# A change to a kernel

A Trainium2 kernel in raw Bass. Each change is traced through the code before it is run; then its result is given, and at the end why.

## The inputs

From the reference program:

~~~python
kernel_name = 'mk_early_fusion_d4_tok_img1024_r4_73052e'
~~~

The reference program's inputs, by name, type and shape:

~~~text
x: float32 [32, 3, 96, 96]
txt: float32 [32, 77, 256]
L0_tok_W: float32 [256, 768]
L0_tok_b: float32 [256]
L0_tok_cls_token: float32 [1, 1, 256]
L0_tok_pos_embedding: float32 [1, 37, 256]
L0_attn_Wq: float32 [256, 256]
L0_attn_Wk: float32 [256, 256]
L0_attn_Wv: float32 [256, 256]
L0_attn_Wp: float32 [256, 256]
L0_attn_bp: float32 [256]
L0_attn_Wr: float32 [16, 16, 128]
L0_attn_br: float32 [16, 128]
L0_ffn_gate_w: float32 [8, 256]
L0_ffn_gate_b: float32 [8]
L0_ffn_expert_bias: float32 [8]
L0_ffn_w1: float32 [8, 256, 1024]
L0_ffn_b1: float32 [8, 1024]
L0_ffn_w2: float32 [8, 1024, 256]
L0_ffn_b2: float32 [8, 256]
L1_attn_w_q: float32 [256, 256]
L1_attn_s_q: float32 []
L1_attn_b_q: float32 [256]
L1_attn_w_k: float32 [256, 256]
L1_attn_s_k: float32 []
L1_attn_b_k: float32 [256]
L1_attn_w_v: float32 [256, 256]
L1_attn_s_v: float32 []
L1_attn_b_v: float32 [256]
L1_attn_w_o: float32 [256, 256]
L1_attn_s_o: float32 []
L1_attn_b_o: float32 [256]
L1_ffn_attn_norm_w: float32 [256]
L1_ffn_ffn_norm_w: float32 [256]
L1_ffn_wq: float32 [256, 256]
L1_ffn_wk: float32 [64, 256]
L1_ffn_wv: float32 [64, 256]
L1_ffn_wo: float32 [256, 256]
L1_ffn_gate_w: float32 [8, 256]
L1_ffn_expert_w: float32 [8, 256, 256]
L2_attn_Wq: float32 [256, 256]
L2_attn_Wf: float32 [256, 256]
L2_attn_Wi: float32 [256, 256]
L2_attn_Wo: float32 [256, 256]
L2_ffn_w_gate: float32 [1024, 256]
L2_ffn_w_up: float32 [1024, 256]
L2_ffn_w_down: float32 [256, 1024]
L3_attn_Wq: float32 [256, 256]
L3_attn_Wk: float32 [256, 256]
L3_attn_Wv: float32 [256, 256]
L3_attn_Wo: float32 [256, 256]
L3_attn_lambda_q1: float32 [8]
L3_attn_lambda_k1: float32 [8]
L3_attn_lambda_q2: float32 [8]
L3_attn_lambda_k2: float32 [8]
L3_attn_subln_w: float32 [16]
L3_ffn_gate_w: float32 [8, 256]
L3_ffn_w1: float32 [8, 256, 256]
L3_ffn_w2: float32 [8, 256, 256]
~~~

## The kernel

This version passes the check below. Parts that the changes do not touch are left out, as marked.

~~~python
import math
from contextlib import ExitStack
import numpy as np
import concourse.bass as bass
from concourse import mybir
F32 = mybir.dt.float32
BF16 = mybir.dt.bfloat16
I32 = mybir.dt.int32
ALU = mybir.AluOpType
ACT = mybir.ActivationFunctionType
AX = mybir.AxisListType
P = 128
# ... lines 13 to 17 left out
T = CLS + NTXT
B = 32
# ... lines 20 to 24 left out
H = 16
DH = D // H
# ... lines 27 to 29 left out
BANK = 512
# ... lines 31 to 36 left out
    def after(self, ins):
        ins.then_inc(self.sem, 1)
        self.n += 1
        self.eng.wait_ge(self.sem, self.base + self.n)
    def end(self):
        assert self.per in (0, self.n), (self.per, self.n)
class Core:
# ... lines 44 to 46 left out
        self.moments = self.sb(stack, "moments", [P, B, 2])
        self.rstd = self.sb(stack, "rstd", [P, B])
        self.ident = self.sb(stack, "ident", [P, P])
        self.ones = self.sb(stack, "ones", [P, P])
    def sb(self, stack, name, shape, dt=F32):
        return stack.enter_context(self.nc.sbuf_tensor(name, shape, dt))
    def banks(self, stack, name, n, dt=F32):
        return stack.enter_context(self.nc.psum_tensor(name, [P, n, BANK], dt))
    def sems(self, names, phase):
        made = [self.nc.alloc_semaphore(f"{phase}_{n}") for n in names.split()]
# ... lines 57 to 72 left out
    for n, (src, _) in enumerate(tiles):
# ... lines 74 to 80 left out
    for n, (_, dst) in enumerate(tiles):
# ... lines 82 to 84 left out
    (zero, made) = c.sems("zero made", "const")
    with c.nc.Block() as block:
        @block.vector
        def _(dve):
            dve.memset(c.ones[:], 1.0)
        @block.gpsimd
        def _(pool):
            pool.memset(c.ident[:], 0.0).then_inc(zero, 1)
            pool.wait_ge(zero, 1)
            pool.affine_select(out=c.ident[:], in_=c.ident[:], compare_op=ALU.not_equal, fill=1.0,
                               base=0, pattern=[[-1, P]], channel_multiplier=1).then_inc(made, 1)
            pool.wait_ge(made, 1)
def inverse_deviation(c, eps, ph):
    added, rooted, inverted = c.sems("added rooted inverted", ph + "_rstd")
    with c.nc.Block() as block:
        @block.vector
        def _(dve):
            dve.tensor_scalar(c.rstd[:T, :], c.moments[:T, :, 1], eps, None, ALU.add).then_inc(added, 1)
            dve.wait_ge(rooted, 1)
            dve.reciprocal(c.rstd[:T, :], c.rstd[:T, :]).then_inc(inverted, 1)
            dve.wait_ge(inverted, 1)
        @block.scalar
        def _(act):
            act.wait_ge(added, 1)
            act.activation(c.rstd[:T, :], c.rstd[:T, :], ACT.Sqrt).then_inc(rooted, 1)
# ... lines 110 to 123 left out
            def _(sp):
                sp.dma_start(weight[:], a["tok_w"]).then_inc(fixed_in, 16)
                sp.dma_start(base[:CLS, :], a["tok_pos"]).then_inc(fixed_in, 16)
                sp.dma_start(first[:CLS, :], row(a["tok_b"], CLS)).then_inc(fixed_in, 16)
                sp.wait_ge(fixed_in, 48)
                sp.dma_start(first[0:1, :], a["tok_cls"]).then_inc(cls_in, 16)
                with sp.Fori(0, NG // 2) as i:
                    for u in range(2):
                        sp.wait_ge(summed, 2 * i + u + 1)
                        sp.dma_start(patches[:, u], a["patches"][bass.ds(2 * i + u, 1)].rearrange(
                            "a p k g c -> p (a k) g c")).then_inc(patch_in[u], 16)
            @block.scalar
            def _(act):
                act.dma_start(c.resid[CLS:T, :, :], a["txt"]).then_inc(text_in, 16)
# ... lines 138 to 177 left out
        def _(sp):
            sp.dma_start(out.rearrange("b t d -> t b d"), c.resid[:T, :, :]).then_inc(stored, 16)
            sp.wait_ge(stored, 16)
def normalize(dve, c, z, g, scale=None):
    for j in range(G):
        b = G * g + j
        last = dve.tensor_scalar(z[:T, j, :], c.tile(b), c.mean(b),
                                 c.scale(b) if scale is None else scale[:T, bass.ds(b, 1)],
                                 ALU.subtract, ALU.mult)
    return last
# ... lines 188 to 212 left out
def tile_stats(dve, c, link, six, g):
    return stats(dve, link, six, [(c.tile(G * g + j), flat(c.moments[:T, bass.ds(G * g + j, 1), :]))
                                  for j in range(G)])
NEXT = ("z0", "z1", "q0", "q1", "k0", "k1", "v0", "v1")
LAST = ("o0", "o1", "y0", "y1")
ORDER = ("z0", "z1", "q0", "q1", "k0", "k1", "o0", "o1", "v0", "v1", "y0", "y1")
def steps(part):
    return [x for x in ORDER if not (part == "first" and x in LAST or part == "last" and x in NEXT)]
# ... lines 221 to 226 stand in the diff
TAU_3 = 2 * math.pi - TAU_1 - TAU_2
TAU_IN = 2 * math.pi * (1 - 2.0 ** -22)
def random_feature_attention(c, a):
    nc = c.nc
    inverse_deviation(c, 1e-5, "rff")
    with ExitStack() as st:
        wq, wk, wv, wp = (c.sb(st, f"rff_w{n}", [P, KD, D]) for n in "qkvp")
        wr = c.sb(st, "rff_wr", [P, H, RFF])
# ... lines 235 to 243 left out
        v1 = c.sb(st, "rff_v1", [P, 2, G, H, DH + 1])
# ... lines 245 to 252 left out
        o = c.sb(st, "rff_o", [P, 2, G, D])
# ... lines 254 to 260 stand in the diff
         size_ready, waves_ready, pair_sum, pair_ready, mix_sum, mix_ready, o_ready, link_first, link_pairs,
         link_last) = c.sems(
# ... lines 263 to 268 stand in the diff
            return []
        with nc.Block() as block:
            @block.sync
            def _(sp):
                for w, name in ((wq, "rff_wq"), (wk, "rff_wk"), (wv, "rff_wv"), (wp, "rff_wp"),
                                (br, "rff_br"), (bp, "rff_bp")):
                    sp.dma_start(w[:], a[name]).then_inc(w_in, 16)
                sp.wait_ge(cleared, 1)
# ... lines 277 to 291 stand in the diff
                    if x == "o0":
                        pe.wait_ge(o_ready, g + 1)
                    if x[0] in "zo":
                        src = z if x[0] == "z" else o[:, q]
                        for j in range(G):
                            last = pe.transpose(px[:, 0, j * T:(j + 1) * T], src[:T, j, k * P:(k + 1) * P],
                                                c.ident[:T, :T])
                    elif x[0] in "qk":
                        w = wq if x[0] == "q" else wk
# ... lines 301 to 312 left out
                    last.then_inc(step_sum, 1)
                def angles(g, parity, h):
                    r = H * g + h
                    if not (isinstance(g, int) and r < 2):
                        pe.wait_ge(less_ready, r - 1)
                    for s, src in enumerate((qt, kt)):
                        last = pe.matmul(pp[:, 2 * (h % 2) + s, :N], wr[:, h, :], src[:, parity, h // 8, :],
                                         start=True, stop=True)
                    last.then_inc(angle_sum, 1)
# ... lines 322 to 339 left out
                def group(g, q, part):
                    pe.wait_ge(step_done, first_step(g, part))
                    for h in range(H):
                        if h + 2 < H:
                            angles(g, q, h + 2)
                        elif part != "last":
                            angles(g + 1, 1 - q, h + 2 - H)
# ... lines 347 to 349 left out
                        elif part != "first":
                            mix(g - 1, 1 - q, H - 1)
# ... lines 352 to 362 stand in the diff
                        group(2 * i + 1 + u, (1 + u) % 2, "pairs")
                group(NG - 1, 1, "last")
                mix(NG - 1, 1, H - 1)
                for count, x in enumerate(LAST):
                    step(x, NG - 1, 1, BEFORE_LAST + count)
# ... lines 368 to 375 stand in the diff
                    act.wait_ge(step_sum, count + 1)
                    dst = {"z": zt, "q": qt[:, q], "k": kt[:, q], "o": ot}[x[0]]
                    act.activation(dst[:, k, :], px[:, 0, :N], ACT.Copy).then_inc(step_done, 1)
                def group(g, q, part):
                    for h in range(H):
# ... lines 381 to 390 left out
                        if h:
# ... lines 392 to 398 stand in the diff
                        group(2 * i + 1 + u, (1 + u) % 2, "pairs")
                group(NG - 1, 1, "last")
                for count, x in enumerate(LAST):
# ... lines 402 to 408 stand in the diff
                dve.wait_ge(w_in, 96)
                prep.after(dve.tensor_scalar(turns[:], br[:], 1 / (2 * math.pi), ROUND, ALU.mult, ALU.add))
                prep.after(dve.tensor_scalar(turns[:], turns[:], ROUND, None, ALU.subtract))
                for part in (TAU_1, TAU_2, TAU_3):
                    prep.after(dve.scalar_tensor_tensor(br[:], turns[:], -part, br[:], ALU.mult, ALU.add))
                prep.after(dve.tensor_scalar(br[:], br[:], 1 / (2 * math.pi), None, ALU.mult))
                dve.tensor_scalar(brs[:], br[:], TAU_IN, None, ALU.mult)
                dve.wait_ge(wr_in, 16 * (P // DH))
# ... lines 417 to 423 stand in the diff
                    pair_of = (2 * k, 2 * k + 1)
                    dve.wait_ge(step_sum, count + 1)
                    if x[0] == "v":
                        dve.tensor_copy(v1[:T, parity, 2 * k:2 * k + 2, :, 0:DH],
                                        px[:T, 0, :].rearrange("p (j h d) -> p j h d", j=2, h=H))\
                           .then_inc(step_done, 1)
                        return
                    for j in pair_of:
                        last = dve.tensor_tensor(c.tile(G * g + j), px[:T, 0, j % 2 * D:(j % 2 + 1) * D],
                                                 c.tile(G * g + j), ALU.add)
                    last.then_inc(step_done, 1)
                    dve.wait_ge(step_done, count + 1)
# ... lines 436 to 452 left out
                def group(link, g, q, part):
                    if part != "last":
                        normalize(dve, c, z, g + 1).then_inc(z_ready, 1)
                    for h in range(H):
# ... lines 457 to 464 left out
                        if h >= 1:
# ... lines 466 to 468 left out
                            for x, count in carried(part, h - 1):
                                read(link, x, g - 1 if x in LAST else g + 1, 1 - q, first_step(g, part) + count)
                        elif part != "first":
                            keep_pair(r - 1, H - 1)
# ... lines 473 to 482 stand in the diff
                    for u in range(2):
# ... lines 484 to 493 left out
    def __init__(self, c, st, ph, rows=False):
        self.ph, self.rows = ph, rows
# ... lines 496 to 500 left out
def gather_tokens(c, r, z_of, w_gate, gate_biases, w_norm, a):
    nc = c.nc
    with ExitStack() as st:
        wg = c.sb(st, r.ph + "_wg", [P, KD, E])
        extra = c.sb(st, r.ph + "_extra", [P, 2, E])
        norm = c.sb(st, r.ph + "_norm", [P, KD])
# ... lines 507 to 510 left out
        (w_in, z_ready, zt_sum, zt_ready, copied, logits_sum, logits_ready, link_s) = c.sems(
            "w_in z_ready zt_sum zt_ready copied logits_sum logits_ready link", r.ph + "_gather")
        names = [w_gate] + list(gate_biases) + ([w_norm] if w_norm else [])
        with nc.Block() as block:
            @block.sync
            def _(sp):
                sp.dma_start(wg[:], a[w_gate]).then_inc(w_in, 16)
                for n, name in enumerate(gate_biases):
                    sp.dma_start(extra[:T, n, :], row(a[name], T)).then_inc(w_in, 16)
                if w_norm:
                    sp.dma_start(norm[:], a[w_norm]).then_inc(w_in, 16)
            @block.tensor
            def _(pe):
# ... lines 524 to 526 left out
                with pe.Fori(0, NG // 2) as i:
                    for u in range(2):
                        n = 2 * i + u
                        pe.wait_ge(z_ready, n + 1)
# ... lines 531 to 555 left out
            def _(pool):
                pool.sem_inc(copied, 2)
                with pool.Fori(0, NG // 2) as i:
                    for u in range(2):
                        n = 2 * i + u
                        if r.rows:
                            pool.wait_ge(z_ready, n + 1)
                            pool.tensor_copy(r.z[:T, bass.ds(G * n, G), :], z[:T, u]).then_inc(copied, 1)
                        else:
                            pool.wait_ge(zt_ready, n + 3)
                            pool.tensor_copy(r.zt[:, :, bass.ds(N * n, N)], zt[:, u]).then_inc(copied, 1)
            @block.vector
            def _(dve):
# ... lines 569 to 583 left out
                with dve.Fori(0, NG // 2) as i:
                    for u in range(2):
# ... lines 586 to 588 left out
                        z_of(dve, z[:, u], 2 * i + u).then_inc(z_ready, 1)
# ... lines 590 to 615 left out
def route_first(c, r, d):
    with ExitStack() as st:
# ... lines 618 to 620 left out
        before = c.sb(st, "first_before", [P, E, E])
# ... lines 622 to 629 left out
        (made, link_s, shared, prefixed, zero_made, cleared, slotted, sent) = c.sems(
            "made link shared prefixed zero_made cleared slotted sent", "first")
        with c.nc.Block() as block:
            @block.sync
            def _(sp):
                sp.wait_ge(zero_made, 1)
                sp.dma_start(d.x.rearrange("(p a) f -> p a f", p=P),
                             zero[:].unsqueeze(1).to_broadcast([P, NB * NS, D])).then_inc(cleared, 16)
            @block.gpsimd
            def _(pool):
# ... lines 640 to 646 left out
                pool.wait_ge(cleared, 16)
# ... lines 648 to 653 left out
            def _(pe):
                pe.wait_ge(made, 4)
                pe.wait_ge(shared, 1)
                marks = chosen[:T].rearrange("p b e -> p (b e)")
                pe.matmul(pc[:T, 0, :B * E], earlier[:T, :T], marks, start=True, stop=True)
                pe.matmul(pc[:T, 1, :B * E], c.ones[:T, :T], marks, start=True, stop=True).then_inc(prefixed, 1)
# ... lines 660 to 707 left out
        ph = c.banks(st, "blocks_ph", 4)
        py = c.banks(st, "blocks_py", 2)
# ... lines 710 to 712 left out
        x_in, w_in, y_out = (x_in0, x_in1), (w_in0, w_in1), (y_out0, y_out1)
# ... lines 714 to 797 left out
            def _(pool):
                pool.sem_inc(stored, 2)
                with pool.Fori(0, NB // 2) as i:
                    for u in range(2):
                        k = 2 * i + u
                        pool.wait_ge(y_ready, k + 3)
                        pool.dma_start(y_blocks[bass.ds(k, 1)].rearrange("a p s f -> p (a s) f"),
                                       y[:, u]).then_inc(y_out[u], 16)
                        pool.wait_ge(y_out[u], 16 * (i + 1))
                        pool.sem_inc(stored, 1)
# ... lines 808 to 815 left out
            def _(pool):
                for g in range(NG):
                    if g >= 2:
                        pool.wait_ge(done, g - 1)
                    for j in range(G):
                        pool.indirect_dma_start(y[:T, g % 2, j, :], None, d.y, bass.IndirectOffsetOnAxis(
                            ap=d.slot[:T, G * g + j:G * g + j + 1], axis=0)).then_inc(fetched[g % 2], 16)
            @block.vector
            def _(dve):
                link = Link(dve, link_s)
                for g in range(NG):
                    if g >= 1:
                        dve.wait_ge(done, g)
                    dve.wait_ge(fetched[g % 2], 16 * G * (g // 2 + 1))
                    tiles = c.resid[:T, G * g:G * (g + 1), :]
                    link.after(dve.tensor_tensor(tiles, y[:T, g % 2], tiles, ALU.add))
                    stats(dve, link, six, [(c.resid[:T, G * g + j, :], c.moments[:T, G * g + j, :])
                                           for j in range(G)]).then_inc(done, 1)
def experts(c, r, a, names, nf, func, bias):
# ... lines 835 to 837 left out
    with ExitStack() as st:
# ... lines 839 to 841 left out
        loads = 3 if bias else 2
        inner = c.sb(st, r.ph + "_inner", [P, 2, nf, N])
        ph = c.banks(st, r.ph + "_ph", 4)
        py = c.banks(st, r.ph + "_py", 4)
        (w_in0, w_in1, inner_sum, inner_ready, y_sum, added) = c.sems(
            "w_in0 w_in1 inner_sum inner_ready y_sum added", r.ph + "_experts")
        w_in = (w_in0, w_in1)
        with nc.Block() as block:
            @block.sync
            def _(sp):
                with sp.Fori(0, E // 2) as i:
                    for v in range(2):
                        sp.wait_ge(y_sum, NG * (2 * i + v + 1))
                        sp.dma_start(w1[:, v], a[w1n][bass.ds(2 * i + v, 1)].rearrange(
                            "a p k f -> p (a k) f")).then_inc(w_in[v], 16)
                        if bias:
                            sp.dma_start(b1[:, v], a[bias][bass.ds(2 * i + v, 1)].rearrange(
                                "a p f -> p (a f)")).then_inc(w_in[v], 16)
                        sp.dma_start(w2[:, v], a[w2n][bass.ds(2 * i + v, 1)].rearrange(
                            "a p k f -> p (a k) f")).then_inc(w_in[v], 16)
            @block.tensor
            def _(pe):
                pe.sem_inc(y_sum, 2 * NG)
                with pe.Fori(0, E // 2) as i:
                    for v in range(2):
                        with pe.Fori(0, NG // 2) as q:
                            for u in range(2):
                                n = NG * (2 * i + v) + 2 * q + u
                                if u == 0:
                                    pe.wait_ge(w_in[v], 16 * loads * (i + 1))
# ... lines 872 to 889 left out
            def _(act):
                act.sem_inc(inner_ready, 4)
                with act.Fori(0, E // 2) as i:
                    for v in range(2):
                        with act.Fori(0, NG // 2) as q:
                            for u in range(2):
                                n = NG * (2 * i + v) + 2 * q + u
                                if bias and u == 0:
                                    act.wait_ge(w_in[v], 16 * loads * (i + 1))
# ... lines 899 to 926 left out
            def _(dve):
                dve.sem_inc(done, 1)
                with dve.Fori(0, NG) as g:
                    link = Link(dve, link_s, g, 2)
                    dve.wait_ge(done, g + 1)
                    tile_stats(dve, c, link, six, g).then_inc(done, 1)
                    link.end()
# ... lines 934 to 945 left out
    def __init__(self, ph, dm=DH, kv=H, scale=DH ** -0.5, causal=False, affine=False, norm=None,
                 differential=False, keep=None):
        self.ph, self.dm, self.kv, self.scale, self.causal = ph, dm, kv, scale, causal
        self.affine, self.norm, self.differential, self.keep = affine, norm, differential, keep
# ... lines 950 to 952 left out
def softmax_attention(c, a, s):
    nc = c.nc
    ph, dm = s.ph, s.dm
# ... lines 956 to 959 left out
    with ExitStack() as st:
        wq, wk, wo = (c.sb(st, f"{ph}_w{n}", [P, KD, D]) for n in "qko")
        wv = c.sb(st, ph + "_wv", [P, KD, s.kv * DH])
# ... lines 963 to 966 left out
        norm = c.sb(st, ph + "_norm", [P, KD])
# ... lines 968 to 974 left out
        scale2 = c.sb(st, ph + "_scale2", [P, B])
# ... lines 976 to 981 left out
        v1 = c.sb(st, ph + "_v1", [P, 2, G, s.kv, DH + 1])
# ... lines 983 to 990 left out
        ot = c.sb(st, ph + "_ot", [P, KD, N])
# ... lines 992 to 1006 stand in the diff
            loads += [(factors[:, n:n + 1], row(a[f"{ph}_s{x}"], P)) for n, x in enumerate("qkvo")]
        if s.norm:
            loads += [(norm[:], a[s.norm])]
        if s.differential:
# ... lines 1011 to 1016 stand in the diff
                return [(ORDER[at], steps(part).index(ORDER[at]))]
# ... lines 1018 to 1021 left out
            return n * NX // maps, n % (maps // NX)
# ... lines 1023 to 1028 stand in the diff
            def _(pool):
                pool.memset(own[:], 1.0).then_inc(own_made, 1)
                pool.memset(future[:], 0.0).then_inc(own_made, 1)
                pool.tensor_copy(identh[:], c.ident[:]).then_inc(own_made, 1)
                pool.wait_ge(own_made, 3)
                pool.affine_select(out=own[:], in_=own[:], compare_op=ALU.is_ge, fill=0.0, base=0,
                                   pattern=[[-dm, nh]], channel_multiplier=1).then_inc(own_made, 1)
                pool.affine_select(out=future[:], in_=future[:], compare_op=ALU.is_ge, fill=-1e30, base=0,
                                   pattern=[[0, 4], [-1, T]], channel_multiplier=1).then_inc(own_made, 1)
                pool.wait_ge(own_made, 5)
                pool.affine_select(out=own[:], in_=own[:], compare_op=ALU.is_ge, fill=0.0, base=dm - 1,
                                   pattern=[[dm, nh]], channel_multiplier=-1).then_inc(own_made, 1)
                pool.wait_ge(own_made, 6)
                def mask(g, q, n, ready):
                    j, m0 = at(n)
                    if n == 0:
                        pool.wait_ge(step_done, ready)
                    pool.wait_ge(score_sum, nr * g + n + 1)
# ... lines 1047 to 1051 left out
                    last.then_inc(masked, 1)
                def group(g, q, part):
                    for n in range(1, nr):
# ... lines 1055 to 1061 stand in the diff
                        group(2 * i + 1 + u, (1 + u) % 2, "pairs")
                group(NG - 1, 1, "last")
            @block.tensor
# ... lines 1065 to 1075 stand in the diff
                        if k == 0:
                            pe.wait_ge(z_ready, g + 1)
                        for j in range(G):
                            last = pe.transpose(px[:, 0, j * T:(j + 1) * T], z[:T, j, k * P:(k + 1) * P],
                                                c.ident[:T, :T])
                    elif x[0] in "qk":
                        w = wq if x[0] == "q" else wk
# ... lines 1083 to 1100 left out
                    last.then_inc(step_sum, 1)
                def scores(g, q, n):
                    j, m0 = at(n)
                    pe.wait_ge(masked, nr * g + n + 1)
# ... lines 1105 to 1113 left out
                    last.then_inc(score_sum, 1)
# ... lines 1115 to 1135 left out
                def group(g, q, part):
# ... lines 1137 to 1140 left out
                    pe.wait_ge(step_done, first_step(g, part))
                    for n in range(nr):
# ... lines 1143 to 1153 left out
                        turn(g, n, 3)
                        mix(g, q, n, 2)
# ... lines 1156 to 1162 stand in the diff
                    for u in range(2):
                        group(2 * i + 1 + u, (1 + u) % 2, "pairs")
                group(NG - 1, 1, "last")
                for count, x in enumerate(LAST):
                    step(x, NG - 1, 1, BEFORE_LAST + count)
# ... lines 1168 to 1181 stand in the diff
                    bank = px[:, 0, :N]
                    act.wait_ge(step_sum, count + 1)
                    if x[0] == "z":
                        last = act.activation(zt[:, k, :], bank, ACT.Copy, scale=norm[:, k:k + 1] if s.norm else 1.0)
                    elif x[0] == "o":
# ... lines 1187 to 1194 left out
                    last.then_inc(step_done, 1)
                def root(g):
                    act.wait_ge(square_ready, g + 1)
                    act.activation(roots[:T, :], roots[:T, :], ACT.Sqrt).then_inc(root_ready, 1)
                def group(g, q, part):
# ... lines 1200 to 1202 left out
                    for n in range(nr):
# ... lines 1204 to 1208 left out
                        for q4 in range(4):
# ... lines 1210 to 1212 left out
                            act.activation(pt[:T, n % 2, 4 * q4:4 * q4 + 4, :].rearrange("p x t -> p (x t)"),
                                           pp[:T, q4 % 2, :N], ACT.Copy).then_inc(kept, 1)
                        carry(n, 2)
# ... lines 1216 to 1222 stand in the diff
                        group(2 * i + 1 + u, (1 + u) % 2, "pairs")
                group(NG - 1, 1, "last")
                if s.differential:
                    root(NG - 1)
                for count, x in enumerate(LAST):
# ... lines 1228 to 1236 stand in the diff
                    prep.after(last)
                    dve.tensor_reduce(lams[:T, :], lam[:T, 0:4:2, :], AX.X, ALU.add).then_inc(lam_sum, 1)
                    dve.wait_ge(lam_exp, 1)
# ... lines 1240 to 1256 stand in the diff
                    dve.wait_ge(score_sum, r + 3)
                    link.after(dve.tensor_reduce(high.rearrange("p (c x) -> p c x", c=4), score, AX.X, ALU.max))
# ... lines 1259 to 1296 left out
                def norm_heads(link, g, parity):
                    heads = o[:T, parity].rearrange("p j (h d) -> p (j h) d", d=DH)
                    dve.wait_ge(root_ready, g + 1)
                    link.after(dve.reciprocal(roots[:T, :], roots[:T, :]))
                    link.after(dve.tensor_tensor(heads, heads, roots[:T, :].unsqueeze(2)
                                                 .to_broadcast([T, G * H, DH]), ALU.mult))
# ... lines 1303 to 1309 stand in the diff
                    pair = (2 * k, 2 * k + 1)
                    dve.wait_ge(step_sum, count + 1)
                    if x[0] == "v":
                        for j in pair:
                            src = px[:T, 0, j % 2 * D:j % 2 * D + s.kv * DH].rearrange("p (h d) -> p h d", d=DH)
                            dst = v1[:T, parity, j, :, 0:DH]
                            if s.affine:
# ... lines 1317 to 1321 left out
                        last.then_inc(step_done, 1)
# ... lines 1323 to 1325 left out
                    if s.affine:
# ... lines 1327 to 1329 left out
                        last.then_inc(step_done, 1)
                        dve.wait_ge(step_done, count + 1)
# ... lines 1332 to 1334 left out
                    elif s.keep is not None:
# ... lines 1336 to 1342 left out
                        last.then_inc(step_done, 1)
                        dve.wait_ge(step_done, count + 1)
# ... lines 1345 to 1348 left out
                    else:
                        for j in pair:
                            last = dve.tensor_tensor(tiles[j % 2], y[j % 2], tiles[j % 2], ALU.add)
                        last.then_inc(step_done, 1)
                        dve.wait_ge(step_done, count + 1)
# ... lines 1354 to 1376 left out
                        square(link, q)
# ... lines 1378 to 1387 stand in the diff
                    link = Link(dve, link_pairs, i, per_pairs)
# ... lines 1389 to 1404 left out
        before = c.sb(st, "two_before", [P, E, E])
        most, total = (c.sb(st, f"two_{n}", [P, B]) for n in ("most", "total"))
        made, link_s, less_ready, exp_ready = c.sems("made link less_ready exp_ready", "two")
        with c.nc.Block() as block:
            @block.gpsimd
            def _(pool):
                lower_index(pool, made, before)
            @block.scalar
            def _(act):
                act.wait_ge(less_ready, 1)
                act.activation(r.share[:T], r.share[:T], ACT.Exp).then_inc(exp_ready, 1)
# ... lines 1416 to 1435 left out
        w = c.sb(st, r.ph + "_w", [P, KD, E * D])
        py = c.banks(st, r.ph + "_py", 8)
        w_in, y_sum, added = c.sems("w_in y_sum added", r.ph + "_experts")
        with nc.Block() as block:
            @block.sync
            def _(sp):
                sp.dma_start(w[:], a[name]).then_inc(w_in, 16)
            @block.tensor
            def _(pe):
                pe.wait_ge(w_in, 16)
                with pe.Fori(0, E) as e:
                    for n in range(pairs):
                        pe.wait_ge(added, pairs * e + n + 1)
                        for j in range(2):
                            b = 2 * n + j
                            for k in range(KD):
                                last = pe.matmul(py[:T, n % 8, j * D:(j + 1) * D], r.zt[:, k, b * T:(b + 1) * T],
                                                 w[:, k, bass.ds(D * e, D)], start=k == 0, stop=k == KD - 1)
                        last.then_inc(y_sum, 1)
# ... lines 1455 to 1467 left out
def grouped_block(c, a):
    inverse_deviation(c, 1e-5, "gqa")
    with ExitStack() as st:
# ... lines 1471 to 1473 left out
        with c.nc.Block() as block:
            @block.vector
            def _(dve):
                dve.tensor_tensor(c.rstd[:T, :], c.moments[:T, :, 0], c.moments[:T, :, 0], ALU.mult).then_inc(squared, 1)
                dve.wait_ge(squared, 1)
                dve.tensor_tensor(c.moments[:T, :, 1], c.moments[:T, :, 1], c.rstd[:T, :], ALU.add)\
                   .then_inc(squared, 1)
                dve.wait_ge(squared, 2)
# ... lines 1482 to 1497 left out
def route_by_threshold(c, r):
    nc = c.nc
    with ExitStack() as st:
# ... lines 1501 to 1503 left out
        before = c.sb(st, "cap_before", [P, E, E])
        earlier = c.sb(st, "cap_earlier", [P, P])
        most = c.sb(st, "cap_most", [P, B])
        count, level, step, trial, room = (c.sb(st, f"cap_{n}", [P, E]) for n in ("count", "level", "step", "trial", "room"))
        pc = c.banks(st, "cap_pc", 3)
        made, link_s, less_ready, exp_ready, counted, summed, counted2, summed2, marked, prefixed, scan_s = c.sems(
            "made link less_ready exp_ready counted summed counted2 summed2 marked prefixed scan", "cap")
# ... lines 1511 to 1515 left out
            def _(pool):
                lower_index(pool, made, before)
                pool.memset(earlier[:], 1.0).then_inc(made, 1)
                pool.wait_ge(made, 3)
                pool.affine_select(out=earlier[:], in_=earlier[:], compare_op=ALU.is_gt, fill=0.0, base=0,
                                   pattern=[[1, P]], channel_multiplier=-1).then_inc(made, 1)
            @block.scalar
            def _(act):
                act.wait_ge(less_ready, 1)
                act.activation(r.share[:T], r.share[:T], ACT.Exp).then_inc(exp_ready, 1)
            @block.tensor
            def _(pe):
                with pe.Fori(0, steps) as i:
                    pe.wait_ge(counted, i + 1)
                    pe.matmul(pc[:, 0, :E], c.ones[:T, :], count[:T, :], start=True, stop=True).then_inc(summed, 1)
                pe.wait_ge(counted2, 1)
                pe.matmul(pc[:, 0, :E], c.ones[:T, :], count[:T, :], start=True, stop=True).then_inc(summed2, 1)
                pe.wait_ge(made, 4)
                pe.wait_ge(marked, 1)
                marks = equal[:T].rearrange("p b e -> p (b e)")
                pe.matmul(pc[:T, 1, :B * E], earlier[:T, :T], marks, start=True, stop=True)
                pe.matmul(pc[:T, 2, :B * E], c.ones[:T, :T], marks, start=True, stop=True).then_inc(prefixed, 1)
# ... lines 1538 to 1621 left out
def gated_linear_attention(c, a):
# ... lines 1623 to 1626 left out
    with ExitStack() as st:
        wqf = c.sb(st, "gla_wqf", [P, KD, 2 * D])
        wv, wo = (c.sb(st, f"gla_w{n}", [P, KD, D]) for n in "vo")
# ... lines 1630 to 1638 left out
        after = c.sb(st, "gla_after", [P, 2, G, D])
# ... lines 1640 to 1647 left out
        ps = c.banks(st, "gla_ps", 4)
        px = c.banks(st, "gla_px", 1)
        py = c.banks(st, "gla_py", 1)
# ... lines 1651 to 1658 left out
        with nc.Block() as block:
            @block.sync
            def _(sp):
                for dst, name in ((wqf[:, :, :D], "gla_wq"), (wqf[:, :, D:], "gla_wf"), (wv[:], "gla_wv"),
                                  (wo[:], "gla_wo")):
                    sp.dma_start(dst, a[name]).then_inc(w_in, 16)
            @block.gpsimd
            def _(pool):
# ... lines 1667 to 1675 left out
                def keep(compare, base, pattern, channel, ready):
# ... lines 1677 to 1696 left out
                group(NG - 1, 1, "last")
            @block.tensor
# ... lines 1699 to 1706 stand in the diff
                        pe.wait_ge(done, count)
                    kind, k = x[0], int(x[1])
                    if x == "r0":
                        pe.wait_ge(act_done, made)
                    if x == "z0":
                        pe.wait_ge(z_ready, g + 1)
# ... lines 1713 to 1740 left out
                def increments(r, w):
# ... lines 1742 to 1747 left out
                    last.then_inc(spread, 1)
# ... lines 1749 to 1760 left out
                def group(g, q, part):
                    for w in range(nu):
# ... lines 1763 to 1767 left out
                        elif part != "first":
                            contract(g - 1, 1 - q, nu + w - 2, False)
                        for slots in (GLA_ACT, GLA_DVE):
                            for x, count in carried(slots, g, part, w):
# ... lines 1772 to 1777 stand in the diff
                group(0, 0, "first")
# ... lines 1779 to 1787 left out
            def _(act):
                def read(x, q, count):
# ... lines 1790 to 1809 left out
                def repeat(r, q, w):
                    m, e = w // DH, w % DH
                    act.wait_ge(spread, r + 1)
# ... lines 1813 to 1845 left out
            def _(dve):
                dve.memset(at[:, :, :, :, 0:1], 0.0)
                def read(link, x, g, count):
# ... lines 1849 to 1883 left out
                def group(link, g, q, part):
                    if part != "last":
                        normalize(dve, c, z, g + 1).then_inc(z_ready, 1)
                    for w in range(nu):
# ... lines 1888 to 1890 left out
                        dve.wait_ge(spread, r + 5)
                        dve.wait_ge(taken_ready, r + 1)
                        dve.tensor_tensor_scan(state[:, w % 4].rearrange("p j t -> p (j t)"),
                                               at[:, q, w // DH].rearrange("p j t -> p (j t)"),
                                               ps[:, w % 4, :G * L], 0.0, ALU.mult, ALU.add).then_inc(state_ready, 1)
# ... lines 1896 to 1904 left out
                normalize(dve, c, z, 0).then_inc(z_ready, 1)
# ... lines 1906 to 1922 left out
def ternary_network(c, a):
# ... lines 1924 to 1926 left out
    with ExitStack() as st:
# ... lines 1928 to 1942 left out
        it = c.sb(st, "bit_it", [P, 2, NF, T], BF16)
# ... lines 1944 to 1946 left out
        px = st.enter_context(nc.psum_tensor("bit_px", [P, 1, 2 * BANK], BF16))
        pi = st.enter_context(nc.psum_tensor("bit_pi", [P, 1, 2 * BANK], BF16))
        py = c.banks(st, "bit_py", 2)
# ... lines 1950 to 1953 left out
        with nc.Block() as block:
            @block.sync
            def _(sp):
                for n, name in enumerate(("bit_gate", "bit_up", "bit_down")):
                    sp.dma_start(w[:, n, :], a[name].rearrange("p k f -> p (k f)")).then_inc(w_in, 16)
# ... lines 1959 to 2048 left out
            def _(dve):
                prep = Link(dve, prep_s)
# ... lines 2051 to 2206 left out
~~~

## The check

Each version is built for the chip and then run in the instruction-level simulator with its race detector on. The run must end, and the outputs must be finite and agree with the reference within bounds. A version can fail by a data race, a semaphore race, a deadlock, NaN or inf, wrong values, a read of memory that it has not written, or a refusal by the build. The simulator fills memory that was never written with NaN and refuses most reads of bytes that still belong to an earlier tile.

## Change 1, to the kernel above

~~~diff
--- before.py
+++ after.py
@@ -221,6 +221,10 @@
 def first_step(g, part):
     return len(NEXT) if part == "first" else len(ORDER) * g + 4
 BEFORE_LAST = first_step(NG - 1, "last") + len(LAST)
+SPREAD = 5
+def spread(count):
+    operand = 0 if count < 2 else 2
+    return max(operand, count - SPREAD + 1 + (count == len(NEXT) - 1))
 RFF = 128
 TAU_1 = 6.28125
 TAU_2 = float(np.float32(round((2 * math.pi - TAU_1) * 2.0 ** 22) / 2.0 ** 22))
@@ -254,7 +258,7 @@
         ot = c.sb(st, "rff_ot", [P, KD, N])
         six = c.sb(st, "rff_six", [P, G, 9])
         pg = c.banks(st, "rff_pg", 1)
-        px = c.banks(st, "rff_px", 1)
+        steps_bank = c.banks(st, "rff_px", 1)
         pp = c.banks(st, "rff_pp", 4)
         pa = c.banks(st, "rff_pa", 2)
         (w_in, wr_in, cleared, fixed, prep_s, z_ready, step_sum, step_done, angle_sum, less_ready,
@@ -263,6 +267,9 @@
             "w_in wr_in cleared fixed prep z_ready step_sum step_done angle_sum less_ready "
             "size_ready waves_ready pair_sum pair_ready mix_sum mix_ready o_ready link_first link_pairs "
             "link_last", "rff")
+        def bank_of(count):
+            n = count % SPREAD
+            return steps_bank if n == SPREAD - 1 else pp[:, n:n + 1]
         def carried(part, h):
             if h < len(ORDER) and ORDER[h] in steps(part):
                 return [(ORDER[h], steps(part).index(ORDER[h]))]
@@ -277,15 +284,19 @@
                 for s in range(P // DH):
                     sp.dma_start(wr[DH * s:DH * (s + 1), s:H:P // DH, :], a["rff_wr"][:, s:H:P // DH, :])\
                       .then_inc(wr_in, 16)
+            @block.gpsimd
+            def _(pool):
+                pool.memset(wr[:], 0.0).then_inc(cleared, 1)
             @block.tensor
             def _(pe):
                 pe.sem_inc(pair_sum, 2)
                 pe.sem_inc(mix_sum, 2)
-                pe.wait_ge(w_in, 96)
-                pe.wait_ge(fixed, 1)
-                def step(x, g, q, count):
-                    if not (isinstance(count, int) and count == 0):
+                def step(x, g, q, count, alone=False):
+                    if not alone:
                         pe.wait_ge(step_done, count)
+                    elif spread(count):
+                        pe.wait_ge(step_done, spread(count))
+                    px = bank_of(count) if alone else steps_bank
                     k = int(x[1])
                     if x == "z0":
                         pe.wait_ge(z_ready, g + 1)
@@ -352,11 +363,13 @@
                         for x, count in carried(part, h):
                             step(x, g - 1 if x in LAST else g + 1, 1 - q, first_step(g, part) + count)
                 for count, x in enumerate(NEXT):
-                    step(x, 0, 0, count)
-                    if x == "k1":
-                        pe.wait_ge(step_done, count + 1)
-                        angles(0, 0, 0)
-                        angles(0, 0, 1)
+                    if x == "q0":
+                        pe.wait_ge(w_in, 96)
+                    step(x, 0, 0, count, alone=True)
+                pe.wait_ge(fixed, 1)
+                pe.wait_ge(step_done, len(NEXT))
+                angles(0, 0, 0)
+                angles(0, 0, 1)
                 group(0, 0, "first")
                 with pe.Fori(0, NG // 2 - 1) as i:
                     for u in range(2):
@@ -368,8 +381,7 @@
             @block.scalar
             def _(act):
                 act.sem_inc(waves_ready, 2)
-                act.wait_ge(fixed, 1)
-                def read(x, q, count):
+                def read(x, q, count, px=steps_bank):
                     if x[0] not in "zqko":
                         return
                     k = int(x[1])
@@ -392,7 +404,8 @@
                             for x, count in carried(part, h - 1):
                                 read(x, 1 - q, first_step(g, part) + count)
                 for count, x in enumerate(NEXT):
-                    read(x, 0, count)
+                    read(x, 0, count, bank_of(count))
+                act.wait_ge(fixed, 1)
                 group(0, 0, "first")
                 with act.Fori(0, NG // 2 - 1) as i:
                     for u in range(2):
@@ -402,7 +415,7 @@
                     read(x, 1, BEFORE_LAST + count)
             @block.vector
             def _(dve):
-                dve.memset(wr[:], 0.0).then_inc(cleared, 1)
+                normalize(dve, c, z, 0).then_inc(z_ready, 1)
                 dve.memset(v1[:, :, :, :, DH:DH + 1], 1.0)
                 dve.memset(quarter[:], math.pi / 2)
                 prep = Link(dve, prep_s)
@@ -417,7 +430,7 @@
                 dve.tensor_scalar(wr[:], wr[:], 1 / (2 * math.pi), None, ALU.mult).then_inc(fixed, 1)
                 dve.sem_inc(pair_ready, 2)
                 dve.sem_inc(mix_ready, 1)
-                def read(link, x, g, parity, count):
+                def read(link, x, g, parity, count, px=steps_bank):
                     if x[0] not in "vy":
                         return
                     k = int(x[1])
@@ -473,10 +486,9 @@
                         if h == 1 and part != "first":
                             keep_mix(g - 1, H // 4 - 1)
                             divide(link, g - 1, 1 - q)
-                normalize(dve, c, z, 0).then_inc(z_ready, 1)
                 link = Link(dve, link_first)
                 for count, x in enumerate(NEXT):
-                    read(link, x, 0, 0, count)
+                    read(link, x, 0, 0, count, bank_of(count))
                 group(link, 0, 0, "first")
                 with dve.Fori(0, NG // 2 - 1) as i:
                     link = Link(dve, link_pairs, i, 2 * (H + 2 + 3))
@@ -992,15 +1004,15 @@
         six = c.sb(st, ph + "_six", [P, G, 9])
         ps = c.banks(st, ph + "_ps", 4)
         pp = c.banks(st, ph + "_pp", 2)
-        px = c.banks(st, ph + "_px", 1)
+        steps_bank = c.banks(st, ph + "_px", 1)
         po = c.banks(st, ph + "_po", 1)
-        (w_in, own_made, prep_s, lam_sum, lam_exp, z_ready, step_sum, step_done, masked, score_sum,
+        (matrices_in, w_in, own_made, prep_s, lam_sum, lam_exp, z_ready, step_sum, step_done, masked, score_sum,
          less_ready, exp_ready, turned, kept, mix_sum, mix_ready, square_ready, root_ready, o_ready,
          link_first, link_pairs, link_last) = c.sems(
-            "w_in own_made prep lam_sum lam_exp z_ready step_sum step_done masked score_sum "
+            "matrices_in w_in own_made prep lam_sum lam_exp z_ready step_sum step_done masked score_sum "
             "less_ready exp_ready turned kept mix_sum mix_ready square_ready root_ready o_ready "
             "link_first link_pairs link_last", ph)
-        loads = [(wq[:], a[ph + "_wq"]), (wk[:], a[ph + "_wk"]), (wv[:], a[ph + "_wv"]), (wo[:], a[ph + "_wo"])]
+        loads = []
         if s.affine:
             loads += [(fore[:, 0, :], a[ph + "_bq"]), (fore[:, 1, :], a[ph + "_bk"]),
                       (vbias[:T, :], row(a[ph + "_bv"], T)), (obias[:T, :], row(a[ph + "_bo"], T))]
@@ -1011,6 +1023,9 @@
             loads += [(lam[:T, n, :], row(a[f"{ph}_lambda_{x}"], T)) for n, x in enumerate(("q1", "k1", "q2", "k2"))]
             loads += [(subln[:T, :], row(a[ph + "_subln"], T))]
         per_slot = 3 if nr == 4 else 2
+        def bank_of(count):
+            n = count % SPREAD
+            return steps_bank if n == SPREAD - 1 else ps[:, n:n + 1]
         def carried(part, n, slot):
             at = per_slot * n + slot
             if slot < per_slot and at < len(ORDER) and ORDER[at] in steps(part):
@@ -1023,6 +1038,8 @@
         with nc.Block() as block:
             @block.sync
             def _(sp):
+                for w, n in ((wq, "q"), (wk, "k"), (wv, "v"), (wo, "o")):
+                    sp.dma_start(w[:], a[f"{ph}_w{n}"]).then_inc(matrices_in, 16)
                 for dst, src in loads:
                     sp.dma_start(dst, src).then_inc(w_in, 16)
             @block.gpsimd
@@ -1055,7 +1072,7 @@
                         mask(g, q, n, None)
                     if part != "last":
                         mask(g + 1, 1 - q, 0, first_step(g, part) + 6)
-                mask(0, 0, 0, 6)
+                mask(0, 0, 0, len(NEXT))
                 group(0, 0, "first")
                 with pool.Fori(0, NG // 2 - 1) as i:
                     for u in range(2):
@@ -1065,11 +1082,12 @@
             def _(pe):
                 pe.sem_inc(score_sum, 2)
                 pe.sem_inc(mix_sum, 2)
-                pe.wait_ge(w_in, 16 * len(loads))
-                pe.wait_ge(own_made, 6)
-                def step(x, g, q, count):
-                    if not (isinstance(count, int) and count == 0):
+                def step(x, g, q, count, alone=False):
+                    if not alone:
                         pe.wait_ge(step_done, count)
+                    elif spread(count):
+                        pe.wait_ge(step_done, spread(count))
+                    px = bank_of(count) if alone else steps_bank
                     k = int(x[1])
                     bank = px[:, 0, :N]
                     if x[0] == "z":
@@ -1156,7 +1174,11 @@
                         carry(n, 2)
                         mix(g, q, n, 3)
                 for count, x in enumerate(NEXT):
-                    step(x, 0, 0, count)
+                    if x == "q0":
+                        pe.wait_ge(matrices_in, 64)
+                    step(x, 0, 0, count, alone=True)
+                pe.wait_ge(own_made, 6)
+                pe.wait_ge(step_done, len(NEXT))
                 scores(0, 0, 0)
                 group(0, 0, "first")
                 with pe.Fori(0, NG // 2 - 1) as i:
@@ -1168,14 +1190,15 @@
             @block.scalar
             def _(act):
                 act.sem_inc(kept, 2)
-                act.wait_ge(w_in, 16 * len(loads))
+                if s.keep is not None:
+                    act.wait_ge(lam_sum, 1)
+                    act.activation(scale2[:T, :], scale2[:T, :], ACT.Sqrt).then_inc(lam_exp, 1)
+                if loads:
+                    act.wait_ge(w_in, 16 * len(loads))
                 if s.differential:
                     act.wait_ge(lam_sum, 1)
                     act.activation(lams[:T, :], lams[:T, :], ACT.Exp).then_inc(lam_exp, 1)
-                if s.keep is not None:
-                    act.wait_ge(lam_sum, 1)
-                    act.activation(scale2[:T, :], scale2[:T, :], ACT.Sqrt).then_inc(lam_exp, 1)
-                def read(x, q, count):
+                def read(x, q, count, px=steps_bank):
                     if x[0] not in "zqko":
                         return
                     k = int(x[1])
@@ -1216,7 +1239,7 @@
                         if s.differential and part != "first" and n == 0:
                             root(g - 1)
                 for count, x in enumerate(NEXT):
-                    read(x, 0, count)
+                    read(x, 0, count, bank_of(count))
                 group(0, 0, "first")
                 with act.Fori(0, NG // 2 - 1) as i:
                     for u in range(2):
@@ -1228,9 +1251,20 @@
                     read(x, 1, BEFORE_LAST + count)
             @block.vector
             def _(dve):
-                dve.memset(v1[:], 1.0)
                 prep = Link(dve, prep_s)
-                dve.wait_ge(w_in, 16 * len(loads))
+                if s.keep is not None:
+                    prep.after(dve.tensor_tensor(scale2[:T, :], c.rstd[:T, :], c.rstd[:T, :], ALU.mult))
+                    prep.after(dve.tensor_tensor(scale2[:T, :], scale2[:T, :], c.moments[:T, :, 1], ALU.mult))
+                    dve.tensor_scalar(scale2[:T, :], scale2[:T, :], 1e-6, None, ALU.add).then_inc(lam_sum, 1)
+                    dve.wait_ge(lam_exp, 1)
+                    prep.after(dve.reciprocal(scale2[:T, :], scale2[:T, :]))
+                    prep.after(dve.tensor_tensor(scale2[:T, :], scale2[:T, :], c.rstd[:T, :], ALU.mult))
+                def start(g):
+                    normalize(dve, c, z, g, scale2 if s.keep is not None else None).then_inc(z_ready, 1)
+                start(0)
+                dve.memset(v1[:, :, :, :, DH:DH + 1], 1.0)
+                if loads:
+                    dve.wait_ge(w_in, 16 * len(loads))
                 if s.differential:
                     for n in range(2):
                         last = dve.tensor_tensor(lam[:T, 2 * n, :], lam[:T, 2 * n, :], lam[:T, 2 * n + 1, :], ALU.mult)
@@ -1240,17 +1274,8 @@
                     prep.after(dve.tensor_tensor(neglam[:T, :], lams[:T, 1:2], lams[:T, 0:1], ALU.subtract))
                     dve.tensor_scalar(neglam[:T, :], neglam[:T, :], -LAMBDA_INIT, None, ALU.add)
                     dve.tensor_scalar(subln[:T, :], subln[:T, :], 1.0 - LAMBDA_INIT, None, ALU.mult)
-                if s.keep is not None:
-                    prep.after(dve.tensor_tensor(scale2[:T, :], c.rstd[:T, :], c.rstd[:T, :], ALU.mult))
-                    prep.after(dve.tensor_tensor(scale2[:T, :], scale2[:T, :], c.moments[:T, :, 1], ALU.mult))
-                    dve.tensor_scalar(scale2[:T, :], scale2[:T, :], 1e-6, None, ALU.add).then_inc(lam_sum, 1)
-                    dve.wait_ge(lam_exp, 1)
-                    prep.after(dve.reciprocal(scale2[:T, :], scale2[:T, :]))
-                    prep.after(dve.tensor_tensor(scale2[:T, :], scale2[:T, :], c.rstd[:T, :], ALU.mult))
                 prep.after(dve.memset(six[:], 0.0))
                 dve.sem_inc(mix_ready, 1)
-                def start(g):
-                    normalize(dve, c, z, g, scale2 if s.keep is not None else None).then_inc(z_ready, 1)
                 def subtract_most(link, r, n):
                     score = ps[:T, :, :N].rearrange("p c (x t) -> p c x t", x=4)
                     high = most[:T, n % 2, :]
@@ -1303,7 +1328,7 @@
                     last = dve.tensor_tensor(heads, heads, subln[:T, :].unsqueeze(1)
                                              .to_broadcast([T, G * H, DH]), ALU.mult)
                     last.then_inc(o_ready, 1)
-                def read(link, x, g, parity, count):
+                def read(link, x, g, parity, count, px=steps_bank):
                     if x[0] not in "vy":
                         return
                     k = int(x[1])
@@ -1378,10 +1403,9 @@
                 per_round = 4 if s.differential else 2
                 per_pairs = 2 * (nr * per_round + (5 if s.differential else 0) + 2 * bool(s.affine)
                                  + 4 * (s.keep is not None) + 3)
-                start(0)
                 link = Link(dve, link_first)
                 for count, x in enumerate(NEXT):
-                    read(link, x, 0, 0, count)
+                    read(link, x, 0, 0, count, bank_of(count))
                 subtract_most(link, 0, 0)
                 group(link, 0, 0, "first")
                 with dve.Fori(0, NG // 2 - 1) as i:
@@ -1699,8 +1723,6 @@
             def _(pe):
                 pe.sem_inc(o_sum, 4)
                 pe.sem_inc(spread, 4)
-                pe.wait_ge(w_in, 64)
-                pe.wait_ge(made, 9)
                 def step(x, g, count, made):
                     done = act_done if x in GLA_ACT else dve_done
                     if not (isinstance(count, int) and count == 0):
@@ -1772,6 +1794,10 @@
                                 step(x, g - 1 if x in GLA_LAST else g + 1, count,
                                      gla_before(g, part, "z1") + 1 if x == "r0" else None)
                 for x in GLA_NEXT:
+                    if x == "r0":
+                        pe.wait_ge(w_in, 64)
+                    if x == "f0":
+                        pe.wait_ge(made, 9)
                     step(x, 0, gla_alone(x), gla_alone("z1") + 1)
                 for w in range(4):
                     increments(w, w)
~~~

### Trace

1. Hunks in order.
 - New module constants: `SPREAD = 5` and `spread(count)`.
 - Feature attention: `px` becomes `steps_bank`, and `bank_of(count)` picks one of `pp` banks 0 to 3 or `steps_bank`.
 - `wr` is cleared by gpsimd instead of vector.
 - PE `step` gets `alone`. The `w_in` wait moves to `q0`, `fixed` moves to before `angles`, and a wait for `step_done` 8 is added.
 - Scalar: the `fixed` wait moves later, and reads take `bank_of(count)`. Vector: `normalize(..., 0)` moves first.
 - Softmax attention: new semaphore `matrices_in`, `loads` without the four matrices, the same bank rotation over `ps`, and pool mask wait 6 becomes 8.
 - Softmax PE waits move. The `keep` preparation moves forward on scalar and vector, `start(0)` moves forward, and the `v1` memset covers only column DH.
 - GLA: the PE waits for `w_in` and `made` move to `r0` and `f0`.

2. Name check. `spread` is now a module function, and GLA has a semaphore called `spread` (`pe.sem_inc(spread, 4)`). That one is a local of `gated_linear_attention`. The feature and softmax semaphore lists contain no `spread`, so `spread(count)` there reaches the function. No clash.

3. Values of `spread(count)` and banks for NEXT = z0 z1 q0 q1 k0 k1 v0 v1:
 - count 0, 1: wait 0, banks 0, 1.
 - count 2: wait 2, bank 2. Count 3: wait 2, bank 3. Count 4: wait 2, `steps_bank`.
 - count 5: max(2, 1) = 2, bank 0 again.
 - count 6: max(2, 2) = 2, bank 1 again.
 - count 7: max(2, 7-5+1+1) = 4, bank 2 again.

4. Is the data in a reused bank already read? Scalar reads counts 0 to 5 in order (`if x[0] not in "zqko": return`), and vector reads 6 and 7 (`"vy"`). Both increment `step_done` on completion. Before step 5, only scalar increments can exist, so value 2 means z0 and z1 were read. Bank 0 is free, and both halves of `zt` are ready for q0 onward. Before step 6, the same holds for bank 1. Before step 7, value 4 is either scalar's 0, 1, 2, 3 or scalar's 0, 1, 2 plus vector's 6. In both cases q0 (bank 2) has been read. The bytes are safe by counting.

5. Is the semaphore itself determinate at step 7? PE issues step 6 with `last.then_inc(step_sum, 1)`, bringing `step_sum` to 7. From then on vector may pass `dve.wait_ge(step_sum, count + 1)` with count 6, and its copy does `.then_inc(step_done, 1)`. Scalar meanwhile works through counts 2 to 5 with `.then_inc(step_done, 1)` each. Nothing orders scalar's reads of q0 to k1 with vector's read of v0: PE no longer waits for 6 between them, as `pe.wait_ge(step_done, count)` did, and neither engine waits on the other in `read`. PE then executes `pe.wait_ge(step_done, 4)`. The fourth increment can be scalar's for q1 or vector's for v0.

6. Did the earlier form have this? There, every step waited for `step_done >= count`, so only one increment was outstanding and each value named one instruction. The new form leaves up to five outstanding across two engines. A wait at the total, `pe.wait_ge(step_done, len(NEXT))` = 8, is met by one set of increments only and is sound. The mask wait, moved from 6 to 8, is likewise at the total. The wait for 4 is the partial one. The `+ (count == len(NEXT) - 1)` term repairs which data are safe, but it does not make the increment that meets the wait unique. GLA uses `act_done` and `dve_done` for its two readers, while this code puts two unordered readers on one semaphore.

7. Could a later vector instruction be held so that v0 always comes last? In feature attention vector waits for `w_in` 96 and `wr_in`, while PE also waits for `w_in` 96 before q0. Both waits follow DMAs, and no wait on scalar's progress appears. With softmax and empty `loads` even those are absent. The ambiguity stays open and occurs in both phases.

8. PSUM neighbours. Scalar may read bank 0 (k1) while vector reads bank 1 or 2. PE writes bank 2 only at step 7, after q0 was read, and `steps_bank` is separate. Concurrent accesses are in different banks, which the Trainium skill's PSUM page requires of engines. After the wait for 8, `angles` and `scores` write `pp` and `ps`. Closed.

9. `wr`: `pool.memset(wr[:], 0.0).then_inc(cleared, 1)` writes SBUF, legal for gpsimd. SP waits `cleared` before its DMAs, and vector scales `wr` after `dve.wait_ge(wr_in, ...)`. PE reads it after `fixed`. Scalar's early reads are plain copies to `zt`, `qt`, `kt`, and its `group` follows `fixed`. Closed.

10. `normalize(dve, c, z, 0)` reads `c.rstd`, made in the earlier `inverse_deviation` block, and no other write to `z` precedes it. PE waits `z_ready` at z0. Closed.

11. Softmax waits. PE transposes need `z` and `c.ident`; matrices are covered by `matrices_in` 64, equal to four DMAs of 16. Scalar's `norm` and biases follow its wait on `w_in`, vector's likewise. `identh` and `future` on PE follow `own_made` 6. With `keep`, vector produces `scale2` and raises `lam_sum`, scalar takes the root and raises `lam_exp`, then vector continues to `start(0)`; no circular wait. A spec with both `keep` and `differential` would reuse `lam_sum` at 1; no printed line shows such a spec.

12. `v1`: the read of v writes columns 0 to DH-1 of `:T`, and the memset writes column DH. The mix operand is left out, but the columns are covered for the tokens.

13. GLA: `r0` carries `pe.wait_ge(act_done, made)` with made from `z1`, which fits the first use after the transposes. GLA_NEXT and the bodies are left out, so nothing is settled against it.

14. Weighing. No deadlock, unwritten read or illegal operand is found, and values should be right because the counting of step 4 protects the banks. The remaining fault is step 7 of NEXT: a wait for 4 on `step_done` that scalar's fourth or vector's first increment can meet, unordered, in feature attention first. The forecast is that the detector reports it as a semaphore race. The main doubt is whether the detector tolerates a partial wait whose every outcome is safe.

Verdict before the run: it fails with a semaphore race (chance of passing: 33 in 100).

### Result

The version failed with a semaphore race.

~~~text
SemaphoreRace: DVE (I-2628) increments semaphore 110:rff_step_done from 6 to 7 and is not ordered after PE (I-482)'s wait for it >= 4, which can be met by Activation (I-2040) (incremented it to 3), Activation (I-2042) (incremented it to 4) and also by Activation (I-2040) (incremented it to 3) and this update: on hardware the wait may pass after either.
~~~

## Trying a fix

Step 5 found it: the wait >= 4 by PE (I-482) is step 7's, Activation (I-2040) and (I-2042) supply increments 3 and 4, and DVE (I-2628) is vector's unordered increment for v0. Softmax attention shares `spread`, so one mended line serves both phases.

~~~diff
--- before.py
+++ after.py
@@ -225,5 +225,5 @@
 def spread(count):
     operand = 0 if count < 2 else 2
-    return max(operand, count - SPREAD + 1 + (count == len(NEXT) - 1))
+    return max(operand, count - SPREAD + 1 + (count == len(NEXT) - 2))
 RFF = 128
 TAU_1 = 6.28125
~~~

Counts 6 and 7 now both wait for 3. Before v0 is issued only scalar can increment, so 3 means z0, z1 and q0 were read, which frees banks 0 to 2. Vector's increment for v0 follows step 6, hence those three increments, so the repeated wait is safe too. No deadlock appears, since scalar's reads need only earlier steps. The moved GLA waits rest on left-out lines and could hide a second fault. Chance of passing: 80 in 100.

The patched version passed the check.

The run confirms the mended count in `spread`; the patched version was not run on a chip. The patch cures the fault: only scalar's first three increments can meet either wait for 3. It orders a little more than the bytes need: v0's step now waits for q0's read as well, though bank 1 needs only z1's. In exchange v1's wait drops from 4 to 3. The GLA waits, which the forecast doubted, pass unchanged.

## Why change 1 failed

An increment that a `>=` wait did not count is safe when it is ordered after that wait, or after the increments that the wait counted; the message reports one ordered after neither. Before the change, `pe.wait_ge(step_done, count)` at every count above 0 gave one order.

By counting, either outcome leaves q0 read, so on the code a chip would not have been harmed by this wait.

The trace in hindsight. Steps 5 and 6 decided it. Step 4's counting also holds: three scalar increments plus v0's already include q0. The result settles step 14's doubt: the detector objects even when every outcome is safe.

Step 6 is false in "every step waited for `step_done >= count`": count 0 had no wait. It is also wrong to call the wait for 4 "the partial one": the waits for 2 are partial too, but scalar's first two increments alone can meet them. Its "up to five outstanding across two engines" holds: once v0's step is issued with 2 reached, four of scalar's and one of vector's are outstanding. Step 8's "PE writes bank 2 only at step 7" leaves out q0's own step at count 2, which writes that bank first; its conclusion stands, since scalar's read of q0 waits for that write through `step_sum`.

The patched version's waits for 3 are partial as well and pass, so a partial wait as such is not the fault. Steps 12 and 13 rested on left-out lines and said so; step 11's doubt about a combined spec is not settled.

To carry over. When a change lets a producer run ahead of two consumer engines that increment one semaphore, list for each partial wait which increments can reach its value. Safe bank contents do not make the wait sound; where every increment is 1, as on `step_done`, each one that it does not count has to be ordered after the wait or after the increments that it counts.
